# A change to a kernel

A Trainium2 kernel in raw Bass. Each change is traced through the code before it is run; then its result is given, and at the end why.

## The inputs

The reference program's inputs, by name, type and shape:

~~~text
L0_attn_x: float32 [8, 1024, 256]
L0_attn_Wq: float32 [256, 256]
L0_attn_Wk: float32 [256, 256]
L0_attn_Wv: float32 [256, 256]
L0_attn_Wo: float32 [256, 256]
L0_attn_Wa: float32 [256, 16]
L0_attn_ba: float32 [16]
L0_attn_Wb: float32 [256, 16]
L0_attn_bb: float32 [16]
L0_attn_Wgd: float32 [256, 128]
L0_attn_Wgu: float32 [128, 256]
L0_attn_rms_w: float32 [16, 16]
L0_attn_qcw: float32 [256, 4]
L0_attn_qcb: float32 [256]
L0_attn_kcw: float32 [256, 4]
L0_attn_kcb: float32 [256]
L0_attn_vcw: float32 [256, 4]
L0_attn_vcb: float32 [256]
L0_ffn_gate_w: float32 [256, 8]
L0_ffn_w1: float32 [8, 256, 512]
L0_ffn_b1: float32 [8, 512]
L0_ffn_ln1_g: float32 [8, 512]
L0_ffn_ln1_b: float32 [8, 512]
L0_ffn_w2: float32 [8, 512, 256]
L0_ffn_b2: float32 [8, 256]
L0_ffn_ln_g: float32 [256]
L0_ffn_ln_b: float32 [256]
~~~

## The kernel

This version passes the check below. Parts that the changes do not touch are left out, as marked.

~~~python
from contextlib import ExitStack
import concourse.bass as bass
from concourse import mybir
F32 = mybir.dt.float32
F16 = mybir.dt.float16
I32 = mybir.dt.int32
ALU = mybir.AluOpType
ACT = mybir.ActivationFunctionType
AX = mybir.AxisListType.X
P = 128
B, T, D = 8, 1024, 256
H, DH = 16, 16
E, HID = 8, 512
TB = 128
NB = T // TB
KC = D // P
MC = HID // P
TAPS = 4
HALO = TAPS - 1
GRP = 3 * KC
HB = B // 2
HT = HB * TB
SUB = HT // P
XS = 4
UNITS = 2 * E
GT = 8
NG = TB // GT
STEP = 9
LN_EPS = 1e-5
RMS_EPS = 1e-6
NORM_MIN = 1e-12
HEAD_STEPS = 3 * 2 + 2 + 3 * 3 + 6
GATE_STEPS = 10
GROUP_STEPS = GT * STEP + 5
BLOCK_STEPS = 2 + 3 * 3
MAGIC = float(0x5F3759DF)
def bass_delta_moe(nc, x, wqkv, cw, wab, wgd, wgu, wo, gate, w1, w2, b2, rows, cols, out):
    ctx = ExitStack()
    with ctx:
        def sb(name, shape, dt=F32):
            return ctx.enter_context(nc.sbuf_tensor(name, shape, dt))
        def ps(name, shape):
            return ctx.enter_context(nc.psum_tensor(name, shape, F32))
        def sem(name):
            return ctx.enter_context(nc.semaphore(name))
        qkv_dram = nc.dram_tensor("qkv_scratch", (2, 3, B, H * DH, TB), F32, kind="Internal").ap()
        ab_dram = nc.dram_tensor("ab_scratch", (2, 2, B, H, TB), F32, kind="Internal").ap()
        o_dram = nc.dram_tensor("o_scratch", (2, B, H * DH, TB), F32, kind="Internal").ap()
        ecol_dram = nc.dram_tensor("ecol_scratch", (E, P, 3 * MC), F32, kind="Internal").ap()
        w1_dram = nc.dram_tensor("w1_scratch", (E, P, 2 * KC * HID), F16, kind="Internal").ap()
# ... lines 51 to 53 left out
        minus_half = sb("minus_half", [P, P])
        CONSTS = (1.5, -1.0)
# ... lines 56 to 66 left out
        rows_sb = sb("rows_sb", [P, 2, D])
        NCOL = cols.shape[1]
# ... lines 69 to 72 left out
        ECOL = 3 * MC
# ... lines 74 to 78 left out
        junk = sb("junk", [P, D])
        stat = sb("stat", [P, XS, 6])
        acc = sb("acc", [P, 2, B, D])
# ... lines 82 to 98 left out
        head_tmp = sb("head_tmp", [P, DH, TB])
# ... lines 100 to 119 left out
        ecol_sb = sb("ecol_sb", [P, 2, 3, MC])
        share = sb("share", [P, 4, HB])
        hid = sb("hid", [P, 3, MC, HT])
        RAW = 2
        sq = sb("sq", [P, MC, HT])
        var_sb = sb("var_sb", [P, SUB])
        rstd = sb("rstd", [P, SUB])
        rstd_b = sb("rstd_b", [P, HT])
        y_sb = sb("y_sb", [P, SUB, D])
        oT = head_tmp
        oT_v = oT[:, :, :].rearrange("p (g b) t -> p g b t", g=KC)
        s_sb = sb("s_sb", [P, D])
        x_res = sb("x_res", [P, 2, D])
        fstat = sb("fstat", [P, 6])
        sq_flat = sq[:, :, :].rearrange("p m t -> p (m t)")
        gate_o = sq[:, 0:KC, :]
        gd_sb = sq[:, KC, :]
        z = sq_flat[:, 3 * HT:3 * HT + D]
        z2 = sq_flat[:, 3 * HT + D:3 * HT + 2 * D]
        stage = y_sb[:, :, :].rearrange("p c d -> p (c d)").rearrange("p (s t) -> p s t", s=2)
        ab_stage = hid[0:2 * H, 0, 0:2, :]
        xT32 = hid[:, 1, 0, :].rearrange("p (s k t) -> p s k t", s=2, k=KC)
        res = sb("res", [P, 2, D])
        pool_spare = sb("pool_spare", [P, 1])
        h_ps = ps("h_ps", [P, MC, HT])
        y_ps = ps("y_ps", [P, SUB, D])
        r_ps = ps("r_ps", [P, HT])
        m_ps = ps("m_ps", [P, HT])
# ... lines 148 to 163 left out
        HAND = 2
        FIRST = 1
        AHEAD = 2 * MC + 1
        N_CONST = 8 + len(CONSTS)
        N_IN = 13
        M_PREP, M_EXP, M_FIN = 2 * B + 2 * GRP + 2, 2, 2 * (3 + HB)
        def m_prep(tau):
            return 0 if isinstance(tau, int) and tau == 0 else tau * (M_PREP + M_EXP) + (tau - 1) * M_FIN
        def m_exp(tau):
            return (tau + 1) * M_PREP + tau * (M_EXP + M_FIN)
        def m_fin(tau):
            n_prep = NB if isinstance(tau, int) and tau == NB - 1 else tau + 2
            n_exp = NB if isinstance(tau, int) and tau == NB - 1 else tau + 2
            return n_prep * M_PREP + (tau + 1) * M_EXP + tau * M_FIN
        Y = 2 + UNITS
# ... lines 179 to 189 left out
        def schedule(eng, prep, experts, final):
            prep(0, 0)
            experts(0, 0)
            prep(1, 1)
            with eng.Fori(0, (NB - 2) // 2) as m:
                for j in range(2):
                    tau = m * 2 + (j + 1)
                    final(tau - 1, j % 2)
                    experts(tau, (j + 1) % 2)
                    prep(tau + 1, j % 2)
            final(NB - 2, 0)
            experts(NB - 1, 1)
            final(NB - 1, 1)
        def pipelined(first, turn, last):
            def of(eng):
                first()
                turn(0, 0)
                with eng.Fori(0, E // 2 - 1) as ep:
                    for j in range(1, 5):
                        turn(ep, j)
                for j in range(1, 4):
                    turn(E // 2 - 1, j)
                last()
            return of
        def tile_of(dram, tau, b):
            return dram[bass.ds(b, 1), bass.ds(tau * TB, TB), :].rearrange("o t d -> (o t) d")
        @block.sync
        def _(sp):
            sp.sem_inc(s["xn_ready"], XS)
            sp.sem_inc(s["res_done"], HAND)
            for t_ in ("y_full", "rb_sb", "step", "z_silu", "fsq"):
                sp.sem_inc(s[t_], FIRST)
            for o_ in out_s:
                sp.sem_inc(o_, 16 * FIRST)
            for t_ in ("h_done", "a_done"):
                sp.sem_inc(s[t_], AHEAD)
            sp.dma_start(cols_sb[:, :], cols).then_inc(s["w_in"], 16)
            sp.dma_start(rows_sb[:, :, :], rows.rearrange("(o r) d -> o r d", o=1).broadcast_to([P, 2, D])).then_inc(s["w_in"], 16)
            sp.dma_start(taps_b, cw.rearrange("(o k) c -> o k c", o=1).broadcast_to([P, TAPS, 3 * D])).then_inc(s["w_in"], 16)
            sp.dma_start(wqkv_raw, wqkv.rearrange("(k p) c -> p k c", p=P)).then_inc(s["w_in"], 16)
# ... lines 230 to 247 left out
            def prep(tau, par):
# ... lines 249 to 253 left out
                for g in range(GRP):
                    for half in range(2):
                        sp.wait_ge(s["m_free"], m_prep(tau) + 2 * B + g * 2 + half + 1)
                        dst = qkv_dram[par, g // KC, half * HB:(half + 1) * HB, (g % KC) * P:(g % KC + 1) * P, :]
                        sp.dma_start(dst.rearrange("b c t -> c b t"),
                                     stage[:, half, :].rearrange("p (b t) -> p b t", b=HB)).then_inc(qkv_out_s[half], 16)
                for half in range(2):
                    sp.wait_ge(s["m_free"], m_prep(tau) + 2 * B + 2 * GRP + half + 1)
                    for which in range(2):
                        dst = ab_dram[par, which, half * HB:(half + 1) * HB, :, :]
                        sp.dma_start(dst.rearrange("b h t -> h b t"),
                                     ab_stage[which * H:(which + 1) * H, half, :].rearrange("p (b t) -> p b t", b=HB)).then_inc(s["ab_out"], 16)
                for half in range(2):
                    sp.wait_ge(qkv_out_s[half], (tau + 1) * GRP * 16)
                sp.wait_ge(s["ab_out"], (tau + 1) * 4 * 16)
                if not (isinstance(tau, int) and tau < 2):
                    sp.wait_ge(s["o_ready"], tau - 1)
                if not (isinstance(tau, int) and tau < 1):
                    sp.wait_ge(s["head_step"], tau * HEAD_STEPS)
                for src, dst in ((1, kq[:, par, 0, :, :]), (0, kq[:, par, 1, :, :]), (2, bv[:, par, :, :])):
                    sp.dma_start(dst.rearrange("p d t -> p (d t)"),
                                 qkv_dram[par, src].rearrange("b (h d) t -> (b h) (d t)", h=H)).then_inc(s["heads_in"], 16)
                for which, dst in ((0, decay[:, par, :]), (1, beta[:, :])):
                    sp.dma_start(dst, ab_dram[par, which].rearrange("b h t -> (b h) t")).then_inc(s["heads_in"], 16)
            def experts(tau, par):
                with sp.Fori(0, E // 2) as ep:
                    for slot in range(2):
                        e = ep * 2 + slot
                        before = (tau * UNITS + ep * 4 + (slot * 2 - 2)) * MC
                        sp.wait_ge(s["h_done"], before + AHEAD)
                        sp.dma_start(w1_sb[:, slot, :, :, :].rearrange("p h k c -> p (h k c)"),
                                     w1_dram[bass.ds(e, 1)].rearrange("o p c -> (o p) c")).then_inc(w1_e_s[slot], 16)
                        sp.wait_ge(s["a_done"], before + AHEAD)
                        sp.dma_start(ecol_sb[:, slot, :, :].rearrange("p n m -> p (n m)"),
                                     ecol_dram[bass.ds(e, 1)].rearrange("o p c -> (o p) c")).then_inc(w1_e_s[slot], 16)
                        sp.wait_ge(s["y_full"], FIRST + tau * Y + ep * 4 + slot * 2)
                        sp.dma_start(w2_sb[:, slot, :, :],
                                     w2[bass.ds(e, 1)].rearrange("o (m p) d -> p (o m) d", p=P)).then_inc(w2_e_s[slot], 16)
            def final(tau, par):
                blocks_in = NB if isinstance(tau, int) and tau == NB - 1 else tau + 2
                sp.wait_ge(s["o_ready"], tau + 1)
                sp.dma_start(o_dram[par].rearrange("b (h j) t -> (b h) (j t)", h=H),
                             kq[:, par, 1, :, :].rearrange("p j t -> p (j t)")).then_inc(s["o_out"], 16)
                sp.wait_ge(s["o_out"], (tau + 1) * 16)
                sp.wait_ge(s["head_step"], blocks_in * HEAD_STEPS - (HEAD_STEPS - 3 * 2))
                for g in range(KC):
                    sp.dma_start(oT_v[:, g, :, :],
                                 o_dram[par].rearrange("b (g c) t -> g c b t", g=KC)[g]).then_inc(s["oT_in"], 16)
                with sp.Fori(0, B // 2) as bp:
                    for slot in range(2):
                        b = bp * 2 + slot
                        sp.wait_ge(s["res_done"], tau * B + b + 1)
                        sp.dma_start(x_res[:, slot, :], tile_of(x, tau, b)).then_inc(x_res_s[slot], 16)
                    for slot in range(2):
                        b = bp * 2 + slot
                        sp.wait_ge(s["res_done"], tau * B + b + HAND + 1)
                        sp.dma_start(tile_of(out, tau, b), res[:, slot, :]).then_inc(out_s[slot], 16)
            schedule(sp, prep, experts, final)
            for q in range(2):
                sp.wait_ge(out_s[q], (FIRST + NB * (B // 2)) * 16)
        @block.tensor
        def _(pe):
            def split3(out_, w_hi, w_lo, x_hi, x_lo, n, of):
                parts = ((w_hi, x_hi), (w_hi, x_lo), (w_lo, x_hi))
                for i, (a_, b_) in enumerate(parts):
                    last = nc.tensor.matmul(out_, a_, b_, start=(n == 0 and i == 0), stop=(n == of - 1 and i == 2))
                return last
            pe.wait_ge(s["const_ready"], N_CONST)
            pe.wait_ge(s["w_in"], N_IN * 16)
            nc.tensor.matmul(r_ps[:, 0:E * MC].rearrange("p (e m) -> p e m", m=MC), over_hid[:, :], b1_col, start=True, stop=True).then_inc(s["b1_ps"], 1)
            pe.wait_ge(s["setup_done"], 1)
            pe.wait_ge(s["b1_ready"], 1)
            def prep(tau, par):
                slots_ = (m_ps, r_ps)
                for bp in range(B // 2):
                    for slot in range(2):
                        i = m_prep(tau) + bp * 4 + slot
                        pe.wait_ge(s["xn_ready"], tau * B + bp * 2 + slot + XS + 1)
                        pe.wait_ge(s["m_free"], i - (1 if bp else slot))
                        for k in range(KC):
                            last = nc.tensor.transpose(slots_[slot][:, k * P:(k + 1) * P],
                                                       acc[:, par, bp * 2 + slot, k * P:(k + 1) * P], ident[:, :])
                        last.then_inc(s["m_full"], 1)
                    for slot in range(2):
                        pe.wait_ge(s["m_free"], m_prep(tau) + bp * 4 + slot + 1)
                        for k in range(KC):
                            last = nc.tensor.matmul(slots_[slot][:, 0:E], xT32[:, slot, k, :], gate_sb[:, k, :],
# ... lines 341 to 344 left out
                for g in range(GRP):
                    for half in range(2):
                        pe.wait_ge(s["m_free"], m_prep(tau) + 2 * B + g * 2 + half - 1)
                        o_ = slots_[half][:, :].rearrange("p (b t) -> p b t", b=HB)
                        for n in range(KC * TAPS):
# ... lines 350 to 355 left out
                for half in range(2):
                    pe.wait_ge(s["m_free"], m_prep(tau) + 2 * B + 2 * GRP + half - 1)
                    o_ = slots_[half][0:2 * H, :].rearrange("p (b t) -> p b t", b=HB)
                    for k in range(KC):
# ... lines 360 to 363 left out
            def experts(tau, par):
                pe.wait_ge(s["comb_ready"], tau + 1)
                for q in range(2):
                    i = m_exp(tau) + q
                    pe.wait_ge(s["m_free"], i)
                    nc.tensor.transpose(m_ps[:, 0:P], comb[:, par, q * HB:(q + 1) * HB, :].rearrange("p b c -> p (b c)"),
                                        ident[:, :]).then_inc(s["m_full"], 1)
                    pe.wait_ge(s["m_free"], i + 1)
                    pe.wait_ge(s["y_free"], tau * Y + q)
                    for b in range(HB):
                        if b > 0:
                            pe.wait_ge(s["b2_part"], (tau * 2 + q) * (HB - 1) + b)
                        nc.tensor.matmul(y_ps[:, b, :], combT[32 * b:32 * b + E, q, :], b2_sb[32 * b:32 * b + E, :],
                                         start=True, stop=True).then_inc(s["b2_part" if b < HB - 1 else "y_full"], 1)
                def h(ep, j, chunks):
                    slot, half = j // 2 % 2, j % 2
                    if half == 0 and 0 in chunks:
                        pe.wait_ge(w1_e_s[slot], (tau * (E // 2) + ep + j // 4 + 1) * 32)
                    if 0 in chunks:
                        pe.wait_ge(s["sq_done"], (tau * UNITS + ep * 4 + j) * MC)
                    rows_ = slice(half * HB, (half + 1) * HB)
                    for m in chunks:
                        for k in range(KC):
                            last = split3(h_ps[:, m, :].rearrange("p (b t) -> p b t", b=HB),
                                          w1_sb[:, slot, 0, k, m * P:(m + 1) * P], w1_sb[:, slot, 1, k, m * P:(m + 1) * P],
                                          xT_hi[:, par, k, rows_, HALO:], xT_lo[:, par, k, rows_, HALO:], k, KC)
                        last.then_inc(s["h_done"], 1)
                def turn(ep, j):
                    u = tau * UNITS + ep * 4 + j
                    pe.wait_ge(s["sq_sum"], u + 1)
                    pe.wait_ge(s["rb_sb"], FIRST + u)
                    for c in range(SUB):
                        last = nc.tensor.matmul(r_ps[:, c:c + 1], sq[:, 0, c * P:(c + 1) * P], over_hid[:, 0:1],
                                                start=True, stop=True)
                    last.then_inc(s["v_ps"], 1)
                    more = not (isinstance(ep, int) and ep * 4 + j == UNITS - 1)
                    if more:
                        h(ep, j + 1, range(0, MC // 2))
                    pe.wait_ge(s["v_rstd"], u + 1)
                    for c in range(SUB):
                        last = nc.tensor.matmul(r_ps[:, c * P:(c + 1) * P], rstd[:, c:c + 1].broadcast_to([P, P]), ident[:, :],
                                                start=True, stop=True)
                    last.then_inc(s["rb_ps"], 1)
                    if more:
                        h(ep, j + 1, range(MC // 2, MC))
                    if not (isinstance(ep, int) and ep * 4 + j == 0):
                        y(ep, j - 1)
                def y(ep, j):
                    slot, hs = j // 2 % 2, j % 2
                    if hs == 0:
                        pe.wait_ge(w2_e_s[slot], (tau * (E // 2) + ep + j // 4 + 1) * 16)
                    pe.wait_ge(s["a_done"], AHEAD + (tau * UNITS + ep * 4 + j + 1) * MC)
                    pe.wait_ge(s["y_free"], tau * Y + 2 + ep * 4 + j)
                    for c in range(SUB):
                        for m in range(MC):
                            last = nc.tensor.matmul(y_ps[:, c, :], hid[:, hs, m, c * P:(c + 1) * P], w2_sb[:, slot, m, :],
                                                    start=m == 0, stop=m == MC - 1)
                    last.then_inc(s["y_full"], 1)
                pipelined(lambda: h(0, 0, range(MC)), turn, lambda: y(E // 2 - 1, 3))(pe)
            def final(tau, par):
                for half in range(2):
                    i = m_fin(tau) + half * (3 + HB)
                    rows_ = slice(half * HB, (half + 1) * HB)
                    pe.wait_ge(s["m_free"], i)
                    for k in range(KC):
                        last = split3(m_ps[:, :].rearrange("p (b t) -> p b t", b=HB), wgd_hi[:, k, :], wgd_lo[:, k, :],
                                      xT_hi[:, par, k, rows_, HALO:], xT_lo[:, par, k, rows_, HALO:], k, KC)
                    last.then_inc(s["m_full"], 1)
                    for g in range(KC):
                        pe.wait_ge(s["m_free"], i + 1 + g)
                        nc.tensor.matmul(m_ps[:, :], wgu_sb[:, g * P:(g + 1) * P], gd_sb,
                                         start=True, stop=True).then_inc(s["m_full"], 1)
                    pe.wait_ge(s["og_done"], tau * 2 + half + 1)
                    for b in range(HB):
                        pe.wait_ge(s["m_free"], i + 3 + b)
                        for g in range(KC):
                            last = nc.tensor.matmul(m_ps[:, 0:D], gate_o[:, g, b * P:(b + 1) * P], wo_sb[:, g, :],
                                                    start=g == 0, stop=g == KC - 1)
                        last.then_inc(s["m_full"], 1)
            schedule(pe, prep, experts, final)
        @block.scalar
        def _(act):
            A = nc.scalar.activation
# ... lines 447 to 449 left out
            def prep(tau, par):
                def stats(b):
                    slot, n = b % XS, tau * B + b
                    act.wait_ge(x_in_s[slot], (tau * (B // XS) + b // XS + 1) * 16)
                    act.wait_ge(s["xstat"], n)
                    A(junk[:, :], x_in[:, slot, :], ACT.Identity, accum_out=stat[:, slot, 0:1]).then_inc(s["xsum"], 1)
                    act.wait_ge(s["xsum"], n + 1)
                    A(stat[:, slot, 1:2], stat[:, slot, 0:1], ACT.Copy, scale=-1.0 / D).then_inc(s["xneg"], 1)
                    act.wait_ge(s["xneg"], n + 1)
                    A(x_in[:, slot, :], x_in[:, slot, :], ACT.Identity, bias=stat[:, slot, 1:2]).then_inc(s["xctr"], 1)
                    act.wait_ge(s["xctr"], n + 1)
                    A(junk[:, :], x_in[:, slot, :], ACT.Square, accum_out=stat[:, slot, 2:3]).then_inc(s["xsq"], 1)
                    act.wait_ge(s["xsq"], n + 1)
                    A(stat[:, slot, 3:4], stat[:, slot, 2:3], ACT.Copy, scale=1.0 / D, bias=LN_EPS).then_inc(s["xstat"], 1)
                def norm(b):
                    act.wait_ge(s["xpow"], tau * B + b + 1)
                    A(acc[:, par, b, :], x_in[:, b % XS, :], ACT.Copy, scale=stat[:, b % XS, 4:5]).then_inc(s["xn_ready"], 1)
                slots_ = (m_ps, r_ps)
                for b in range(2):
# ... lines 469 to 471 left out
                for bp in range(B // 2):
# ... lines 473 to 476 left out
                    for slot in range(2):
# ... lines 478 to 481 left out
                        A(xT_hi[:, par, :, bp * 2 + slot, HALO:],
                          slots_[slot][:, 0:D].rearrange("p (k t) -> p k t", k=KC), ACT.Copy).then_inc(s["m_free"], 1)
                    for b in coming:
                        norm(b)
                    for slot in range(2):
                        act.wait_ge(s["m_full"], i + slot + 3)
                        A(logits[:, bp * 2 + slot, :], slots_[slot][:, 0:E], ACT.Copy).then_inc(s["m_free"], 1)
                act.wait_ge(s["y_added"], tau * Y)
                for g in range(GRP):
                    for half in range(2):
                        act.wait_ge(s["m_full"], m_prep(tau) + 2 * B + g * 2 + half + 1)
                        if not (isinstance(tau, int) and tau == 0 and g == 0):
                            act.wait_ge(qkv_out_s[half], (tau * GRP + g) * 16)
                        A(stage[:, half, :], slots_[half][:, :], ACT.Silu, bias=conv_b[:, g:g + 1]).then_inc(s["m_free"], 1)
                for half in range(2):
                    act.wait_ge(s["m_full"], m_prep(tau) + 2 * B + 2 * GRP + half + 1)
                    act.wait_ge(s["ab_out"], tau * 64)
                    A(ab_stage[:, half, :], slots_[half][0:2 * H, :], ACT.Sigmoid, bias=ab_b).then_inc(s["m_free"], 1)
            def experts(tau, par):
                for half in range(2):
# ... lines 502 to 506 left out
                for q in range(2):
                    i = m_exp(tau) + q
                    act.wait_ge(s["m_full"], i + 1)
                    A(combT[:, q, :], m_ps[:, 0:P], ACT.Copy).then_inc(s["m_free"], 1)
                    act.wait_ge(s["y_full"], FIRST + tau * Y + q + 1)
                    act.wait_ge(s["y_added"], tau * Y + q)
                    A(y_sb[:, :, :].rearrange("p c d -> p (c d)"), y_ps[:, :, :].rearrange("p c d -> p (c d)"),
                      ACT.Copy).then_inc(s["y_free"], 1)
                def evac(ep, j, m):
                    u = tau * UNITS + ep * 4 + j
                    act.wait_ge(s["h_done"], AHEAD + u * MC + m + 1)
                    b1_m = ecol_sb[:, j // 2 % 2, 2, m:m + 1]
                    A(hid[:, RAW, m, :], h_ps[:, m, :], ACT.Identity, bias=b1_m)
                    A(sq[:, m, :], h_ps[:, m, :], ACT.Square, bias=b1_m).then_inc(s["sq_done"], 1)
                def turn(ep, j):
                    u = tau * UNITS + ep * 4 + j
                    slot = j // 2 % 2
                    act.wait_ge(s["v_ps"], u + 1)
                    A(var_sb[:, :], r_ps[:, 0:SUB], ACT.Copy, bias=LN_EPS).then_inc(s["v_sb"], 1)
                    act.wait_ge(s["rb_ps"], u + 1)
                    A(rstd_b[:, :], r_ps[:, :], ACT.Copy).then_inc(s["rb_sb"], 1)
                    A(share[:, j % 4, :], comb[:, par, (j % 2) * HB:(j % 2 + 1) * HB, bass.ds(ep * 2 + j // 2, 1)].rearrange(
                        "p b o -> p (b o)"), ACT.Copy)
                    for m in range(MC):
                        act.wait_ge(s["t_done"], u * MC + m + 1)
                        A(hid[:, j % 2, m, :], hid[:, j % 2, m, :], ACT.Gelu, bias=ecol_sb[:, slot, 1, m:m + 1],
                          scale=ecol_sb[:, slot, 0, m:m + 1]).then_inc(s["a_done"], 1)
                        if not (isinstance(ep, int) and ep * 4 + j == UNITS - 1):
                            evac(ep, j + 1, m)
                    if not (isinstance(ep, int) and ep * 4 + j == 0):
                        y(ep, j - 1)
                def y(ep, j):
                    n = tau * Y + 2 + ep * 4 + j
                    act.wait_ge(s["y_full"], FIRST + n + 1)
                    act.wait_ge(s["y_added"], n)
                    for c in range(SUB):
                        last = A(y_sb[:, c, :], y_ps[:, c, :], ACT.Copy, scale=share[:, j % 4, c:c + 1])
                    last.then_inc(s["y_free"], 1)
                def first():
                    for m in range(MC):
                        evac(0, 0, m)
                pipelined(first, turn, lambda: y(E // 2 - 1, 3))(act)
            def final(tau, par):
                act.wait_ge(s["y_added"], (tau + 1) * Y)
                for half in range(2):
                    i = m_fin(tau) + half * (3 + HB)
                    act.wait_ge(s["m_full"], i + 1)
                    A(gd_sb, m_ps[:, :], ACT.Silu).then_inc(s["m_free"], 1)
                    for g in range(KC):
                        act.wait_ge(s["m_full"], i + 2 + g)
                        A(gate_o[:, g, :], m_ps[:, :], ACT.Sigmoid).then_inc(s["m_free"], 1)
                    for c in range(HB):
                        b = half * HB + c
                        n = tau * B + b
                        act.wait_ge(s["z_silu"], FIRST + n)
                        act.wait_ge(s["fsq"], FIRST + n)
                        A(junk[:, :], acc[:, par, b, :], ACT.Identity, accum_out=fstat[:, 0:1]).then_inc(s["fsum"], 1)
                        act.wait_ge(s["fsum"], n + 1)
                        A(fstat[:, 1:2], fstat[:, 0:1], ACT.Copy, scale=-1.0 / D).then_inc(s["fneg"], 1)
                        act.wait_ge(s["fneg"], n + 1)
                        A(z, acc[:, par, b, :], ACT.Identity, bias=fstat[:, 1:2]).then_inc(s["fctr"], 1)
                        act.wait_ge(s["fctr"], n + 1)
                        A(junk[:, :], z, ACT.Square, accum_out=fstat[:, 2:3]).then_inc(s["fsum2"], 1)
                        act.wait_ge(s["fsum2"], n + 1)
                        A(fstat[:, 3:4], fstat[:, 2:3], ACT.Copy, scale=1.0 / D, bias=LN_EPS).then_inc(s["fsq"], 1)
                        act.wait_ge(s["m_full"], i + 4 + c)
                        act.wait_ge(s["res_done"], n + HAND)
                        A(s_sb[:, :], m_ps[:, 0:D], ACT.Copy).then_inc(s["m_free"], 1)
                        act.wait_ge(s["frstd"], n + 1)
                        A(z, z, ACT.Copy, scale=fstat[:, 4:5]).then_inc(s["z_norm"], 1)
                        act.wait_ge(s["z_ready"], n + 1)
                        A(z2, z, ACT.Silu).then_inc(s["z_silu"], 1)
            schedule(act, prep, experts, final)
        @block.gpsimd
        def _(pool):
            G = nc.gpsimd
            G.memset(ident[:, :], 0.0).then_inc(s["const_ready"], 1)
            G.memset(over_hid[:, :], 1.0 / HID).then_inc(s["const_ready"], 1)
            G.memset(below[:, :, :], 1.0).then_inc(s["const_ready"], 1)
            G.memset(minus_half[:, :], -0.5).then_inc(s["const_ready"], 1)
            G.memset(comb[:, :, :, :], 0.0).then_inc(s["const_ready"], 1)
            for n_, v_ in enumerate(CONSTS):
                G.memset(consts[:, n_:n_ + 1], v_).then_inc(s["const_ready"], 1)
            G.memset(combT[:, :, :], 0.0).then_inc(s["const_ready"], 1)
            pool.wait_ge(s["const_ready"], 3)
            G.affine_select(out=ident[:, :], in_=ident[:, :], compare_op=ALU.not_equal, fill=1.0, base=0,
                            pattern=[[-1, P]], channel_multiplier=1).then_inc(s["const_ready"], 1)
            G.affine_select(out=below[:, :, :], in_=below[:, :, :], compare_op=ALU.is_gt, fill=0.0, base=0,
                            pattern=[[1, E], [-1, E]], channel_multiplier=0).then_inc(s["const_ready"], 1)
            pool.wait_ge(s["w_in"], N_IN * 16)
            n = 0
            def split(hi, lo, full):
                nonlocal n
                G.tensor_copy(hi, full).then_inc(s["wsplit"], 1)
                pool.wait_ge(s["wsplit"], n + 1)
                G.tensor_tensor(lo, full, hi, ALU.subtract).then_inc(s["wsplit"], 1)
                n += 2
            for k in range(KC):
                for tap in range(TAPS):
                    pool.wait_ge(s["wsplit"], n)
                    G.tensor_tensor(wtap, wqkv_raw[:, k, :], taps_b[:, tap, :], ALU.mult).then_inc(s["wsplit"], 1)
                    n += 1
                    pool.wait_ge(s["wsplit"], n)
                    split(wp_hi[:, k, tap, :], wp_lo[:, k, tap, :], wtap)
            split(wab_hi[:, :, :], wab_lo[:, :, :], wab_raw)
            split(wgd_hi[:, :, :], wgd_lo[:, :, :], wgd_raw)
            for g in range(KC):
                G.tensor_scalar(wo_sb[:, g, :], wo_sb[:, g, :], rms_col[:, g:g + 1], None, ALU.mult).then_inc(s["wsplit"], 1)
                n += 1
            G.memset(xT_hi[:, 1, :, :, TB:], 0.0).then_inc(s["wsplit"], 1)
            G.memset(xT_lo[:, 1, :, :, TB:], 0.0).then_inc(s["wsplit"], 1)
            n += 2
            pool.wait_ge(s["wsplit"], n)
            G.memset(o_n[:, 0:1], 0.0).then_inc(s["setup_done"], 1)
            def prep(tau, par):
                for n_, part in enumerate((xT_hi, xT_lo)):
                    G.tensor_copy(part[:, par, :, :, 0:HALO], part[:, 1 - par, :, :, TB:]).then_inc(s["halo_done"], 1)
                def rstd_of(b):
                    slot, n = b % XS, tau * B + b
                    pool.wait_ge(s["xstat"], n + 1)
                    G.tensor_tensor(stat[:, slot, 4:5], stat[:, slot, 3:4], minus_half[:, 0:1], ALU.pow).then_inc(s["xpow"], 1)
                for b in range(2):
                    rstd_of(b)
                for bp in range(B // 2):
                    for b in range(bp * 2 + 2, min(bp * 2 + 4, B)):
                        rstd_of(b)
                    for slot in range(2):
                        b = bp * 2 + slot
                        pool.wait_ge(s["m_free"], m_prep(tau) + bp * 4 + slot + 1)
                        G.tensor_tensor(xT_lo[:, par, :, b, HALO:], xT32[:, slot, :, :],
                                        xT_hi[:, par, :, b, HALO:], ALU.subtract).then_inc(s["x_lo"], 1)
            def experts(tau, par):
                def add(n, half):
                    pool.wait_ge(s["y_free"], n + 1)
                    pool.wait_ge(s["y_added"], n)
                    a_ = acc[:, par, half * HB:(half + 1) * HB, :]
                    G.tensor_tensor(a_, a_, y_sb[:, :, :], ALU.add).then_inc(s["y_added"], 1)
                for q in range(2):
                    add(tau * Y + q, q)
                def sums(ep, j):
                    u = tau * UNITS + ep * 4 + j
                    for q in range(2):
                        pool.wait_ge(s["sq_done"], u * MC + 2 * q + 2)
                        G.tensor_tensor(sq[:, 2 * q, :], sq[:, 2 * q, :], sq[:, 2 * q + 1, :], ALU.add).then_inc(s["sq_part"], 1)
                    pool.wait_ge(s["sq_part"], u * 2 + 2)
                    G.tensor_tensor(sq[:, 0, :], sq[:, 0, :], sq[:, 2, :], ALU.add).then_inc(s["sq_sum"], 1)
                def turn(ep, j):
                    u = tau * UNITS + ep * 4 + j
                    pool.wait_ge(s["v_sb"], u + 1)
                    G.tensor_tensor(rstd[:, :], var_sb[:, :], minus_half[:, 0:SUB], ALU.pow).then_inc(s["v_rstd"], 1)
                    pool.wait_ge(s["rb_sb"], FIRST + u + 1)
                    for m in range(MC):
                        G.tensor_tensor(hid[:, j % 2, m, :], hid[:, RAW, m, :], rstd_b[:, :], ALU.mult).then_inc(s["t_done"], 1)
                    if not (isinstance(ep, int) and ep * 4 + j == UNITS - 1):
                        sums(ep, j + 1)
                    if not (isinstance(ep, int) and ep * 4 + j == 0):
                        y(ep, j - 1)
                def y(ep, j):
                    add(tau * Y + 2 + ep * 4 + j, j % 2)
                pipelined(lambda: sums(0, 0), turn, lambda: y(E // 2 - 1, 3))(pool)
            def final(tau, par):
                pool.wait_ge(s["oT_in"], (tau + 1) * 32)
                for half in range(2):
                    i = m_fin(tau) + half * (3 + HB)
                    for g in range(KC):
                        pool.wait_ge(s["m_free"], i + 2 + g)
                        last = G.tensor_tensor(gate_o[:, g, :].rearrange("p (b t) -> p b t", b=HB),
                                               gate_o[:, g, :].rearrange("p (b t) -> p b t", b=HB),
                                               oT_v[:, g, half * HB:(half + 1) * HB, :], ALU.mult)
                    last.then_inc(s["og_done"], 1)
                    for c in range(HB):
                        b = half * HB + c
                        n = tau * B + b
                        f0 = n * 2
                        def wait(k_):
                            pool.wait_ge(s["fstep"], f0 + k_)
                        pool.wait_ge(s["fsq"], FIRST + n + 1)
                        G.tensor_tensor(fstat[:, 4:5], fstat[:, 3:4], minus_half[:, 0:1], ALU.pow).then_inc(s["frstd"], 1)
                        pool.wait_ge(s["z_norm"], n + 1)
                        G.tensor_tensor(z, z, rows_sb[:, 0, :], ALU.mult).then_inc(s["fstep"], 1)
                        wait(1)
                        G.tensor_tensor(z, z, rows_sb[:, 1, :], ALU.add).then_inc(s["z_ready"], 1)
                        pool.wait_ge(s["z_silu"], FIRST + n + 1)
                        pool.wait_ge(s["m_free"], i + 4 + c)
                        pool.wait_ge(x_res_s[c % 2], (tau * (B // 2) + b // 2 + 1) * 16)
                        pool.wait_ge(out_s[c % 2], (FIRST + tau * (B // 2) + b // 2) * 16)
                        G.tensor_tensor(z2, z2, s_sb[:, :], ALU.mult).then_inc(s["fstep"], 1)
                        wait(2)
                        G.tensor_tensor(res[:, c % 2, :], z2, x_res[:, c % 2, :], ALU.add).then_inc(s["res_done"], 1)
            schedule(pool, prep, experts, final)
        @block.vector
        def _(dve):
            V = nc.vector
            d = [0]
            def setup(ins):
                ins.then_inc(s["dsetup"], 1)
                d[0] += 1
                dve.wait_ge(s["dsetup"], d[0])
# ... lines 705 to 729 left out
            def heads(tau, par):
# ... lines 731 to 733 left out
                def go(ins):
                    ins.then_inc(s["head_step"], 1)
                    n[0] += 1
                    dve.wait_ge(s["head_step"], hs + n[0])
                def dot(out_, a_, b_):
                    go(V.tensor_tensor(head_tmp[:, :, :], a_, b_, ALU.mult))
                    go(V.tensor_reduce(out_, head_tmp[:, :, :].rearrange("p d t -> p t d"), AX, ALU.add))
# ... lines 741 to 762 left out
                def go(ins):
                    ins.then_inc(s["dgate"], 1)
                    n[0] += 1
                    dve.wait_ge(s["dgate"], gs + n[0])
                def bc(ap, shape, where):
                    return ap.rearrange(where, o=1).broadcast_to(shape)
# ... lines 769 to 790 left out
            def recurrence(tau, par):
# ... lines 792 to 794 left out
                with dve.Fori(0, NG) as grp:
                    base = (tau * NG + grp) * GROUP_STEPS
                    n = [0]
                    def do(ins):
                        ins.then_inc(s["step"], 1)
                        n[0] += 1
                        return n[0]
                    def done(k_):
                        dve.wait_ge(s["step"], FIRST + base + k_)
# ... lines 804 to 829 left out
                    def per_token(ap):
                        return ap[:, par, ts_].rearrange("p (t o) -> p t o", o=1).broadcast_to([P, GT, DH])
# ... lines 832 to 845 left out
                def go(ins):
                    ins.then_inc(s["block_step"], 1)
                    n[0] += 1
                    dve.wait_ge(s["block_step"], bs + n[0])
# ... lines 850 to 863 left out
def kernel(**inputs):
# ... lines 865 to 869 left out
    def by_partition(v, chunks):
        return v.reshape(chunks, P).T
# ... lines 872 to 888 left out
    for name, v in arrays.items():
        v = np.ascontiguousarray(v)
        maps[f"in_{name}"] = v
        args.append(nc.dram_tensor(f"in_{name}", v.shape, mybir.dt.from_np(v.dtype), kind="ExternalInput").ap())
    out = nc.dram_tensor("out_0", f["x"].shape, F32, kind="ExternalOutput").ap()
# ... lines 894 to 897 left out
~~~

## The check

Each version is built for the chip and then run in the instruction-level simulator with its race detector on. The run must end, and the outputs must be finite and agree with the reference within bounds. A version can fail by a data race, a semaphore race, a deadlock, NaN or inf, wrong values, a read of memory that it has not written, or a refusal by the build. The simulator fills memory that was never written with NaN and refuses most reads of bytes that still belong to an earlier tile. The race detector takes semaphore waits and drains, with what follows from them, as order. Queue order serves between TensorE's matmuls and transposes, except in the row-tile case below; on another engine it does not order a compute instruction's write after an earlier compute instruction's read, whatever the distance. It also counts as data races, when nothing orders them, two engines on one PSUM bank and 32-partition quadrant, reads included; two matmuls from different row tiles of one tiling mode into one bank and quadrant; and two Pool instructions in which different Q7 cores both read or both write the same 16 partitions, the cores being counted from each operand's start partition. A wait on an engine's compute instruction covers its earlier compute instructions. Most reads of SBUF or PSUM bytes last written under another tensor's name are refused, padding included.

## Change 1, to the kernel above

~~~diff
--- before.py
+++ after.py
@@ -126,16 +126,14 @@
         rstd = sb("rstd", [P, SUB])
         rstd_b = sb("rstd_b", [P, HT])
         y_sb = sb("y_sb", [P, SUB, D])
-        oT = head_tmp
-        oT_v = oT[:, :, :].rearrange("p (g b) t -> p g b t", g=KC)
-        s_sb = sb("s_sb", [P, D])
+        oT_v = hid[:, RAW, :, :].rearrange("p m (b t) -> p (m b) t", t=TB).rearrange("p (g b) t -> p g b t", g=KC)
+        z = hid[:, 1, 1, :].rearrange("p (s d) -> p s d", s=2)
+        z2 = hid[:, 1, 2, :].rearrange("p (s d) -> p s d", s=2)
+        s_sb = hid[:, 1, 3, :].rearrange("p (s d) -> p s d", s=2)
         x_res = sb("x_res", [P, 2, D])
-        fstat = sb("fstat", [P, 6])
-        sq_flat = sq[:, :, :].rearrange("p m t -> p (m t)")
+        fstat = sb("fstat", [P, 2, 6])
         gate_o = sq[:, 0:KC, :]
         gd_sb = sq[:, KC, :]
-        z = sq_flat[:, 3 * HT:3 * HT + D]
-        z2 = sq_flat[:, 3 * HT + D:3 * HT + 2 * D]
         stage = y_sb[:, :, :].rearrange("p c d -> p (c d)").rearrange("p (s t) -> p s t", s=2)
         ab_stage = hid[0:2 * H, 0, 0:2, :]
         xT32 = hid[:, 1, 0, :].rearrange("p (s k t) -> p s k t", s=2, k=KC)
@@ -217,7 +215,8 @@
         def _(sp):
             sp.sem_inc(s["xn_ready"], XS)
             sp.sem_inc(s["res_done"], HAND)
-            for t_ in ("y_full", "rb_sb", "step", "z_silu", "fsq"):
+            sp.sem_inc(s["z_silu"], HAND)
+            for t_ in ("y_full", "rb_sb", "step", "fsq"):
                 sp.sem_inc(s[t_], FIRST)
             for o_ in out_s:
                 sp.sem_inc(o_, 16 * FIRST)
@@ -269,7 +268,7 @@
                 if not (isinstance(tau, int) and tau < 2):
                     sp.wait_ge(s["o_ready"], tau - 1)
                 if not (isinstance(tau, int) and tau < 1):
-                    sp.wait_ge(s["head_step"], tau * HEAD_STEPS)
+                    sp.wait_ge(s["head_step"], tau * HEAD_STEPS - 2)
                 for src, dst in ((1, kq[:, par, 0, :, :]), (0, kq[:, par, 1, :, :]), (2, bv[:, par, :, :])):
                     sp.dma_start(dst.rearrange("p d t -> p (d t)"),
                                  qkv_dram[par, src].rearrange("b (h d) t -> (b h) (d t)", h=H)).then_inc(s["heads_in"], 16)
@@ -290,12 +289,10 @@
                         sp.dma_start(w2_sb[:, slot, :, :],
                                      w2[bass.ds(e, 1)].rearrange("o (m p) d -> p (o m) d", p=P)).then_inc(w2_e_s[slot], 16)
             def final(tau, par):
-                blocks_in = NB if isinstance(tau, int) and tau == NB - 1 else tau + 2
                 sp.wait_ge(s["o_ready"], tau + 1)
                 sp.dma_start(o_dram[par].rearrange("b (h j) t -> (b h) (j t)", h=H),
                              kq[:, par, 1, :, :].rearrange("p j t -> p (j t)")).then_inc(s["o_out"], 16)
                 sp.wait_ge(s["o_out"], (tau + 1) * 16)
-                sp.wait_ge(s["head_step"], blocks_in * HEAD_STEPS - (HEAD_STEPS - 3 * 2))
                 for g in range(KC):
                     sp.dma_start(oT_v[:, g, :, :],
                                  o_dram[par].rearrange("b (g c) t -> g c b t", g=KC)[g]).then_inc(s["oT_in"], 16)
@@ -398,14 +395,14 @@
                     last.then_inc(s["v_ps"], 1)
                     more = not (isinstance(ep, int) and ep * 4 + j == UNITS - 1)
                     if more:
-                        h(ep, j + 1, range(0, MC // 2))
+                        h(ep, j + 1, range(0, 1))
                     pe.wait_ge(s["v_rstd"], u + 1)
                     for c in range(SUB):
                         last = nc.tensor.matmul(r_ps[:, c * P:(c + 1) * P], rstd[:, c:c + 1].broadcast_to([P, P]), ident[:, :],
                                                 start=True, stop=True)
                     last.then_inc(s["rb_ps"], 1)
                     if more:
-                        h(ep, j + 1, range(MC // 2, MC))
+                        h(ep, j + 1, range(1, MC))
                     if not (isinstance(ep, int) and ep * 4 + j == 0):
                         y(ep, j - 1)
                 def y(ep, j):
@@ -529,10 +526,10 @@
                         "p b o -> p (b o)"), ACT.Copy)
                     for m in range(MC):
                         act.wait_ge(s["t_done"], u * MC + m + 1)
+                        if not (isinstance(ep, int) and ep * 4 + j == UNITS - 1):
+                            evac(ep, j + 1, m)
                         A(hid[:, j % 2, m, :], hid[:, j % 2, m, :], ACT.Gelu, bias=ecol_sb[:, slot, 1, m:m + 1],
                           scale=ecol_sb[:, slot, 0, m:m + 1]).then_inc(s["a_done"], 1)
-                        if not (isinstance(ep, int) and ep * 4 + j == UNITS - 1):
-                            evac(ep, j + 1, m)
                     if not (isinstance(ep, int) and ep * 4 + j == 0):
                         y(ep, j - 1)
                 def y(ep, j):
@@ -548,6 +545,20 @@
                 pipelined(first, turn, lambda: y(E // 2 - 1, 3))(act)
             def final(tau, par):
                 act.wait_ge(s["y_added"], (tau + 1) * Y)
+                def stats(b):
+                    n, slot = tau * B + b, b % 2
+                    st = fstat[:, slot, :]
+                    act.wait_ge(s["z_silu"], HAND + n - 1)
+                    act.wait_ge(s["fsq"], FIRST + n)
+                    A(junk[:, :], acc[:, par, b, :], ACT.Identity, accum_out=st[:, 0:1]).then_inc(s["fsum"], 1)
+                    act.wait_ge(s["fsum"], n + 1)
+                    A(st[:, 1:2], st[:, 0:1], ACT.Copy, scale=-1.0 / D).then_inc(s["fneg"], 1)
+                    act.wait_ge(s["fneg"], n + 1)
+                    A(z[:, slot, :], acc[:, par, b, :], ACT.Identity, bias=st[:, 1:2]).then_inc(s["fctr"], 1)
+                    act.wait_ge(s["fctr"], n + 1)
+                    A(junk[:, :], z[:, slot, :], ACT.Square, accum_out=st[:, 2:3]).then_inc(s["fsum2"], 1)
+                    act.wait_ge(s["fsum2"], n + 1)
+                    A(st[:, 3:4], st[:, 2:3], ACT.Copy, scale=1.0 / D, bias=LN_EPS).then_inc(s["fsq"], 1)
                 for half in range(2):
                     i = m_fin(tau) + half * (3 + HB)
                     act.wait_ge(s["m_full"], i + 1)
@@ -555,27 +566,19 @@
                     for g in range(KC):
                         act.wait_ge(s["m_full"], i + 2 + g)
                         A(gate_o[:, g, :], m_ps[:, :], ACT.Sigmoid).then_inc(s["m_free"], 1)
+                    stats(half * HB)
                     for c in range(HB):
                         b = half * HB + c
                         n = tau * B + b
-                        act.wait_ge(s["z_silu"], FIRST + n)
-                        act.wait_ge(s["fsq"], FIRST + n)
-                        A(junk[:, :], acc[:, par, b, :], ACT.Identity, accum_out=fstat[:, 0:1]).then_inc(s["fsum"], 1)
-                        act.wait_ge(s["fsum"], n + 1)
-                        A(fstat[:, 1:2], fstat[:, 0:1], ACT.Copy, scale=-1.0 / D).then_inc(s["fneg"], 1)
-                        act.wait_ge(s["fneg"], n + 1)
-                        A(z, acc[:, par, b, :], ACT.Identity, bias=fstat[:, 1:2]).then_inc(s["fctr"], 1)
-                        act.wait_ge(s["fctr"], n + 1)
-                        A(junk[:, :], z, ACT.Square, accum_out=fstat[:, 2:3]).then_inc(s["fsum2"], 1)
-                        act.wait_ge(s["fsum2"], n + 1)
-                        A(fstat[:, 3:4], fstat[:, 2:3], ACT.Copy, scale=1.0 / D, bias=LN_EPS).then_inc(s["fsq"], 1)
+                        act.wait_ge(s["frstd"], n + 1)
+                        A(z[:, c % 2, :], z[:, c % 2, :], ACT.Copy, scale=fstat[:, c % 2, 4:5]).then_inc(s["z_norm"], 1)
+                        if c + 1 < HB:
+                            stats(b + 1)
                         act.wait_ge(s["m_full"], i + 4 + c)
-                        act.wait_ge(s["res_done"], n + HAND)
-                        A(s_sb[:, :], m_ps[:, 0:D], ACT.Copy).then_inc(s["m_free"], 1)
-                        act.wait_ge(s["frstd"], n + 1)
-                        A(z, z, ACT.Copy, scale=fstat[:, 4:5]).then_inc(s["z_norm"], 1)
+                        act.wait_ge(s["res_done"], n - 1 + HAND)
+                        A(s_sb[:, c % 2, :], m_ps[:, 0:D], ACT.Copy).then_inc(s["m_free"], 1)
                         act.wait_ge(s["z_ready"], n + 1)
-                        A(z2, z, ACT.Silu).then_inc(s["z_silu"], 1)
+                        A(z2[:, c % 2, :], z[:, c % 2, :], ACT.Silu).then_inc(s["z_silu"], 1)
             schedule(act, prep, experts, final)
         @block.gpsimd
         def _(pool):
@@ -666,6 +669,9 @@
                 pipelined(lambda: sums(0, 0), turn, lambda: y(E // 2 - 1, 3))(pool)
             def final(tau, par):
                 pool.wait_ge(s["oT_in"], (tau + 1) * 32)
+                def rstd_of(b):
+                    pool.wait_ge(s["fsq"], FIRST + tau * B + b + 1)
+                    G.tensor_tensor(fstat[:, b % 2, 4:5], fstat[:, b % 2, 3:4], minus_half[:, 0:1], ALU.pow).then_inc(s["frstd"], 1)
                 for half in range(2):
                     i = m_fin(tau) + half * (3 + HB)
                     for g in range(KC):
@@ -674,25 +680,24 @@
                                                gate_o[:, g, :].rearrange("p (b t) -> p b t", b=HB),
                                                oT_v[:, g, half * HB:(half + 1) * HB, :], ALU.mult)
                     last.then_inc(s["og_done"], 1)
+                    rstd_of(half * HB)
                     for c in range(HB):
                         b = half * HB + c
                         n = tau * B + b
-                        f0 = n * 2
-                        def wait(k_):
-                            pool.wait_ge(s["fstep"], f0 + k_)
-                        pool.wait_ge(s["fsq"], FIRST + n + 1)
-                        G.tensor_tensor(fstat[:, 4:5], fstat[:, 3:4], minus_half[:, 0:1], ALU.pow).then_inc(s["frstd"], 1)
+                        zc, z2c = z[:, c % 2, :], z2[:, c % 2, :]
                         pool.wait_ge(s["z_norm"], n + 1)
-                        G.tensor_tensor(z, z, rows_sb[:, 0, :], ALU.mult).then_inc(s["fstep"], 1)
-                        wait(1)
-                        G.tensor_tensor(z, z, rows_sb[:, 1, :], ALU.add).then_inc(s["z_ready"], 1)
-                        pool.wait_ge(s["z_silu"], FIRST + n + 1)
+                        G.tensor_tensor(zc, zc, rows_sb[:, 0, :], ALU.mult).then_inc(s["fstep"], 1)
+                        pool.wait_ge(s["fstep"], n * 2 + 1)
+                        G.tensor_tensor(zc, zc, rows_sb[:, 1, :], ALU.add).then_inc(s["z_ready"], 1)
+                        if c + 1 < HB:
+                            rstd_of(b + 1)
+                        pool.wait_ge(s["z_silu"], HAND + n + 1)
                         pool.wait_ge(s["m_free"], i + 4 + c)
                         pool.wait_ge(x_res_s[c % 2], (tau * (B // 2) + b // 2 + 1) * 16)
                         pool.wait_ge(out_s[c % 2], (FIRST + tau * (B // 2) + b // 2) * 16)
-                        G.tensor_tensor(z2, z2, s_sb[:, :], ALU.mult).then_inc(s["fstep"], 1)
-                        wait(2)
-                        G.tensor_tensor(res[:, c % 2, :], z2, x_res[:, c % 2, :], ALU.add).then_inc(s["res_done"], 1)
+                        G.tensor_tensor(z2c, z2c, s_sb[:, c % 2, :], ALU.mult).then_inc(s["fstep"], 1)
+                        pool.wait_ge(s["fstep"], n * 2 + 2)
+                        G.tensor_tensor(res[:, c % 2, :], z2c, x_res[:, c % 2, :], ALU.add).then_inc(s["res_done"], 1)
             schedule(pool, prep, experts, final)
         @block.vector
         def _(dve):
~~~

### Trace

1. Hunks in order.
 - Aliases: `oT_v` moves from `head_tmp` to `hid[:, RAW]`. `z`, `z2` and `s_sb` become two-slot views of `hid[:, 1, 1..3]`. `fstat` gains a slot axis.
 - Sync start: `z_silu` starts at HAND = 2 instead of 1.
 - Sync prep: the `head_step` wait loosens by 2.
 - Sync final: `blocks_in` and its `head_step` wait go.
 - Tensor turn: the h chunks split 1 + 3 instead of 2 + 2.
 - Scalar turn: `evac(ep, j + 1, m)` moves ahead of the Gelu of m.
 - Scalar final: `stats(b)` is split out and runs one block ahead, slot b % 2.
 - Pool final: `rstd_of(b)` runs one block ahead; z, z2 and s_sb are indexed c % 2.

2. Shapes. `hid[:, RAW]` holds MC x HT = 4 x 512 = 2048 values. `oT_v` is KC x B x TB = 2 x 8 x 128 = 2048. `z` is 512 = 2 x 256. All stay fp32 in SBUF, so ScalarE, Pool and DMA may use them. Space shrinks.

3. Can the earlier evac overwrite something? At turn j, chunk m, Scalar has waited for `t_done` at u*MC + m + 1, so Pool has finished reading `hid[:, RAW, m]` for unit j. `sq[:, m]` of unit j was read by Pool's sums (before `t_done` on Pool, with `sq_sum` waited) and by the variance matmul (before `v_ps`, which Scalar waited for). `ecol_sb` for unit u's slot is reloaded at `before + AHEAD`, which is real count (u-2)*4; the previous users, u-4 and u-3, have both gelu and evac issued earlier. No overlap.

4. Can the 1 + 3 split and the swap deadlock? TensorE issues chunk 0, waits for `v_rstd`, issues `rb_ps`, then chunks 1 to 3, then y(j-1). Scalar's evac(j+1, 0) needs chunk 0 and evac(j+1, 1) needs chunk 1, and neither chunk waits for unit j's gelu. y(j-1) needs `a_done` of unit j-1, issued one turn earlier. The chain advances.

5. Two-slot final pipeline. `stats` for index n waits for `z_silu` >= HAND + n - 1, i.e. n-1 Silus, so Silu n-2, the last reader of that z slot, is done. n = 0 needs 1 and n = 1 needs 2, both given by the initial 2; n = 2 needs 3, one Silu, and Silu 1 is issued only later. `s_sb` and `z2` are rewritten after `res_done` >= n - 1 + HAND, so block n-2's final add is done. Pool takes `rstd_of(b + 1)` after `z_ready` of b; Scalar issues `stats(b + 1)` before it waits for that `z_ready`. At c = 3 neither looks ahead, and half 1 starts with `stats(4)` on slot 0, whose Silu 2 is done. Counts and cycle are sound.

6. z, z2 and s_sb in `hid[:, 1, 1:4]` against experts: Scalar enters final behind `y_added` >= (tau + 1) * Y, which follows every y matmul that reads `hid[:, 1]`. The next experts' Pool writes follow Pool's own final, which waited for the last `z_silu`, and Pool's wait for `y_added` between its two bias adds, which covers its last `res` add.

7. `oT_v` in `hid[:, RAW]`: what orders the sync queue's DMA after experts(tau)'s use of it? The remaining lines are `sp.wait_ge(s["o_ready"], tau + 1)` and `sp.wait_ge(s["o_out"], (tau + 1) * 16)`. Neither names the experts.
 For tau = 0, the schedule runs prep(1, 1) on sync before final(0). That prep waits for `m_free` of the qkv groups, which Scalar gives after `act.wait_ge(s["y_added"], tau * Y)` with tau = 1, so 18 adds. Pool's adds come after all its reads of RAW. Ordered.
 A middle trip, tau = 3, is the same through prep(4). For tau = 6, prep(7) precedes final(6), so that one is ordered too.

8. Last trip, tau = 7: the schedule ends `final(NB - 2, 0)`, `experts(NB - 1, 1)`, `final(NB - 1, 1)`, with no prep between. What has sync waited for in experts(7)? At ep = 3, slot 1: `before` = (112 + 12 + 0)*4, so `h_done` and `a_done` up to 12 units of this block. Then `y_full` >= FIRST + 126 + 14, which is the two bias sums plus y of units 0 to 11. Then final(7) waits for `o_ready` >= 8, stores o, waits for `o_out`, and loads `oT_v`.
 y of unit 11 is issued by TensorE in turn 12. Units 13 to 15 still have `A(hid[:, RAW, m, :], h_ps[:, m, :], ...)` to write, and Pool has `hid[:, RAW, m, :]` to read in turns 13 to 15.

9. Can `o_ready` supply the order? It counts VectorE's recurrence output, stored in `kq[:, par, 1]`. The recurrence's end and VectorE's schedule are left out. The printed parts work on heads, gates and tokens. In experts, the printed unit chain passes among TensorE, Scalar, Pool and sync; no increment in it is waited on by a printed VectorE line, and the recurrence consumes `heads_in` data, ready since prep(7). Nothing printed makes `o_ready` = 8 follow the last units. The old target, `head_tmp`, had the `head_step` wait against VectorE's use of it; the new target has Scalar and Pool as users and got no wait.
 The Trainium skill's DMA page says the ordering an author has for a DMA is semaphores waited on by the issuing queue before issue; here no such wait reaches units 13 to 15. So the DMA write of `hid[:, RAW]` is unordered with Scalar's writes and Pool's reads: a data race in block 7, on any timing under a detector that works from waits.

10. The reader side: Pool waits for `oT_in` >= (tau + 1)*32 and is after its own experts; the next block's evac follows `z_ready`, which follows Pool's gate product. Closed.

11. The `head_step` - 2 wait: it lets the loads, including single-buffered `beta`, start while the last two head steps run. Those lines are left out, so whether they read `beta` cannot be settled.

12. Weighing: step 8's race needs no particular timing to be unordered, and it comes before any value check. If the DMA really landed early, values would be wrong too, but the race would be reported first. Step 11 could add a second race. The forecast is a data race on `hid[:, RAW]` in the last block.

Verdict before the run: it fails with a data race (chance of passing: 8 in 100).

### Result

The version failed with a data race.

~~~text
RaceCondition: Single-core race (core 0)
WRITE(hid) without proper synchronization with prior op READ(hid) which is Pool instruction #1663, but this WRITE is only synchronized with Pool instructions through #1635. The current op is SDMA packets on HWDGE queue of SP (qSPDynamicHW) engines 0,1,2,3,4,5,6,7,8,9,10,11,12,13,14,15 (#596 on engine 0).
Prior Instruction I-10669 :  PL TensorTensor wait:S[rb_sb]>=129 out=[dt.float32@hid_set+2048:[[6144, 128], [1, 512]]] in=[dt.float32@hid_set+4096:[[6144, 128], [1, 512]], dt.float32@rstd_b_set:[[512, 128], [1, 512]]] op=AluOpType.mult  update:S[t_done]++1
Current Instruction I-1052 :  SP DMACopy wait:S[o_out]>=128 out=[dt.float32@hid_set+4096:[[6144, 128], [128, 8], [1, 128]]] in=[dt.float32@o_scratch_set+262144:[[128, 128], [32768, 8], [1, 128]]] queue=qSPDynamicHW mode=Copy oob_is_err=True cce_op=AluOpType.bypass single_packet=False ant_dge_precooked=True  update:S[oT_in]+=16
~~~

## Trying a fix

Step 8 found it. `S[o_out]>=128` is `final(7)`'s DMA into `hid` + 4096, which is `hid[:, RAW]`. Pool #1663 waits for `rb_sb` >= 129, so it is unit 15's first RAW multiply, past #1635. Sync must wait for the block's last `t_done`.

~~~diff
--- before.py
+++ after.py
@@ -294,4 +294,5 @@
                              kq[:, par, 1, :, :].rearrange("p j t -> p (j t)")).then_inc(s["o_out"], 16)
                 sp.wait_ge(s["o_out"], (tau + 1) * 16)
+                sp.wait_ge(s["t_done"], (tau + 1) * UNITS * MC)
                 for g in range(KC):
                     sp.dma_start(oT_v[:, g, :, :],
~~~

Each block adds 16 x 4 = 64 to `t_done`, so `final(7)` waits for 512. That covers every Pool read of RAW and, through `sq_done`, Scalar's writes. Sync has issued all expert loads by then, so no cycle forms. The `head_step` - 2 loads were all issued before the reported DMA without a report. What remains is mostly the last final's two-slot handoffs, which recount soundly, so a pass is likely. Chance of passing: 90 in 100.

The patched version passed the check.

The run confirms that the wait for `t_done` removes the reported race and that no second fault reaches the check. It is a cure, not run on a chip. Before block 7 the wait adds no order, since `prep` already gave it. In block 7 it takes away the `oT_v` load's racing overlap with experts, and it also holds back the first two `x_res` loads, which stand behind it on the queue and did not need it. The `head_step` - 2 wait passed, but no run tested it alone.

## Why change 1 failed

The rule is the check's: only semaphore waits and drains, with what follows from them, order a DMA after Pool's reads and Scalar's writes. Before the change the target was `head_tmp`, guarded by the `head_step` wait, and experts did not touch it. The queue's last expert wait, `y_full` >= 141, reaches Pool only through the `v_rstd` of unit 12.

The Trainium skill's page "DMA: Bandwidth & Descriptors" says that DMA engines do not wait on semaphores: any wait is made by the issuing sequencer before dispatch. A load that landed early would corrupt expert data on a chip; not run.

The trace in hindsight. Step 8 reached the fault, with step 7 clearing the earlier blocks. Step 8 has one false detail: Pool's reads "in turns 13 to 15" should be 12 to 15. The wait on unit 11's `y_full` covers Pool only through the `rstd` of unit 12, so that unit's four multiplies are open as well. At nine Pool instructions per turn that `rstd` lies 28 before #1663, which is #1635. Scalar's writes for units 13 to 15 are counted correctly.

Step 9 rested partly on left-out VectorE lines; the message confirms that `o_ready` gave no order. Step 11 left the `head_step` - 2 wait open. The patched version keeps it and passed, which settles it for the simulator only.

To carry over. When a DMA target is moved onto a buffer with other users, find for every block, the last one included, the wait on the issuing queue that follows those users; in a peeled schedule the last block can lack the stage that supplied it.
